# A change to a kernel

A Trainium2 kernel in raw Bass. Each change is traced through the code before it is run; then its result is given, and at the end why.

## The inputs

The reference program's inputs, by name, type and shape:

~~~text
x: float32 [3125, 128]
src: int32 [100000]
dst: int32 [100000]
edge_type_4: int32 [100000]
edge_weight: float32 [100000]
L0_gnn_W1w: float32 [128, 128]
L0_gnn_W1b: float32 [128]
L0_gnn_U1w: float32 [128, 128]
L0_gnn_U1b: float32 [128]
L0_gnn_W2w: float32 [128, 128]
L0_gnn_W2b: float32 [128]
L0_gnn_U2w: float32 [128, 128]
L0_gnn_U2b: float32 [128]
L0_gnn_W3w: float32 [128, 128]
L0_gnn_W3b: float32 [128]
L0_gnn_U3w: float32 [128, 128]
L0_gnn_U3b: float32 [128]
L0_gnn_bn_g: float32 [128]
L0_gnn_bn_b: float32 [128]
L0_gnn_m_w0: float32 [128, 128]
L0_gnn_m_b0: float32 [128]
L0_gnn_m_bng: float32 [128]
L0_gnn_m_bnb: float32 [128]
L0_gnn_m_w1: float32 [128, 128]
L0_gnn_m_b1: float32 [128]
L1_gnn_W: float32 [4, 128, 128]
L1_gnn_attn_src: float32 [4, 4, 32]
L1_gnn_attn_dst: float32 [4, 4, 32]
L1_gnn_bias: float32 [128]
L1_gnn_ln_gamma: float32 [128]
L1_gnn_ln_beta: float32 [128]
L2_gnn_q_w: float32 [128, 128]
L2_gnn_q_b: float32 [128]
L2_gnn_k_w: float32 [128, 128]
L2_gnn_v_w: float32 [128, 128]
L2_gnn_out_w: float32 [128, 128]
L2_gnn_out_b: float32 [128]
L2_gnn_g1: float32 [128]
L2_gnn_b1: float32 [128]
L2_gnn_lin1_w: float32 [512, 128]
L2_gnn_lin1_b: float32 [512]
L2_gnn_lin2_w: float32 [128, 512]
L2_gnn_lin2_b: float32 [128]
L2_gnn_g2: float32 [128]
L2_gnn_b2: float32 [128]
L3_gnn_Wm: float32 [257, 128]
L3_gnn_bm: float32 [128]
L3_gnn_W1: float32 [256, 128]
L3_gnn_b1: float32 [128]
L3_gnn_W2: float32 [128, 128]
L3_gnn_b2: float32 [128]
~~~

## The kernel

This version passes the check below. Parts that the changes do not touch are left out, as marked.

~~~python
from contextlib import ExitStack, contextmanager
import concourse.bass as bass
from concourse import mybir
F32 = mybir.dt.float32
F16 = mybir.dt.float16
BF16 = mybir.dt.bfloat16
I32 = mybir.dt.int32
ALU = mybir.AluOpType
ACT = mybir.ActivationFunctionType
AX = mybir.AxisListType
P = 128
N, D, E = 3125, 128, 100000
# ... lines 13 to 15 left out
HALF = 14
BODY = 2 * HALF
TURNS = 28
# ... lines 19 to 22 left out
RING = 4
# ... lines 24 to 26 left out
GROUP = 3
# ... lines 28 to 33 left out
HOTS = 4
TABS = 4
SLOT = 132
# ... lines 37 to 41 left out
BATCH = FOUND * P
LEAD = 7
assert PLACED % HOTS == 0 and GROUPS % DEEP == 0 and POOLED % TABS == 0 and sum(SIZES) + PER_HALF == HALF and N == 2 * HALF_N + 1
REL, H1, D1 = 4, 4, 32
RH = REL * H1
# ... lines 47 to 68 left out
def spread(ap, axis, shape):
    return ap.unsqueeze(axis).broadcast_to(shape)
def hold(eng, sem, value):
    eng.wait_ge(sem, value)
    eng.nop(nofuse=True)
# ... lines 74 to 76 left out
    def sem(name):
        sems.append(nc.alloc_semaphore(f"{of}_{name}"))
        return sems[-1]
# ... lines 80 to 84 left out
def allocate(nc, ctx):
    m = Memory()
    def sb(name, shape, dt=F32):
        return ctx.enter_context(nc.sbuf_tensor(name, shape, dt))
# ... lines 89 to 121 left out
    m.arena = sb("arena", [P, ARENA])
    m.psum = ctx.enter_context(nc.psum_tensor("psum", [P, 8, 512], F32))
# ... lines 124 to 155 left out
def setup_phase(nc, m, I):
    with phase(nc, "setup_phase") as sem:
        A = Arena(m)
# ... lines 159 to 195 left out
        hot_made = [sem(f"hot_made{h}") for h in range(2)]
# ... lines 197 to 206 left out
        with nc.Block() as block:
            @block.gpsimd
            def _(eng):
# ... lines 210 to 235 left out
                eng.memset(neutral[:, R1 - RH:R1 + D], -BIG).then_inc(const, 1)
# ... lines 237 to 247 left out
            def _(eng):
# ... lines 249 to 260 left out
                eng.dma_start(m.rows2[EP:EP + 1, :], neutral[0:1, R1 - RH - D - H2:R1 - RH + H2]).then_inc(zeroed, 16)
# ... lines 262 to 307 left out
            def _(eng):
# ... lines 309 to 312 left out
                with eng.Fori(0, TURNS) as i:
                    for h in range(2):
                        eng.wait_ge(hot_made[h], 2 * i + 2)
# ... lines 316 to 324 left out
                eng.matmul(ps[:, 5, 0:P], whole.broadcast_to([P, P]), m.ident[:, :], start=True, stop=True).then_inc(whole_done, 1)
# ... lines 326 to 344 left out
            def _(eng):
# ... lines 346 to 364 left out
                with eng.Fori(0, TURNS) as i:
                    for h in range(2):
                        eng.wait_ge(hot_free[h], i + 1)
                        eng.tensor_tensor(hot_lo[h], spread(iota, 1, [P, HALF, P]),
                                          spread(lo[:, bass.ds(i * BODY + h * HALF, HALF)], 2, [P, HALF, P]), ALU.is_equal).then_inc(hot_made[h], 1)
                        eng.tensor_tensor(hot_hi[h], spread(iota[:, 0:NB], 1, [P, HALF, NB]),
                                          spread(hi[:, bass.ds(i * BODY + h * HALF, HALF)], 2, [P, HALF, NB]), ALU.is_equal).then_inc(hot_made[h], 1)
# ... lines 372 to 431 left out
def layer0_edges(nc, m, I):
    with phase(nc, "layer0_edges") as sem:
        A = Arena(m)
# ... lines 435 to 442 left out
        hot = [A(N + 1, dt=BF16)[:, 0:N] for _ in range(HOTS)]
# ... lines 444 to 452 left out
        sums = ps[:, 7, 0:GROUP * SLOT].rearrange("p (k c) -> p k c", c=SLOT)
# ... lines 454 to 459 left out
        weighed = sem("x_weighed")
# ... lines 461 to 463 left out
        hot_made = sem("one_hots_made")
        put = sem("columns_placed")
        ranked = sem("rows_named")
        summed = sem("rows_summed")
# ... lines 468 to 475 left out
        with nc.Block() as block:
            @block.sync
            def _(eng):
# ... lines 479 to 503 left out
                eng.wait_ge(dst_cleared, 16 * (RH // 4))
# ... lines 505 to 525 left out
            def _(eng):
                eng.memset(zeros, 0.0).then_inc(cleared, 1)
                eng.tensor_scalar(order_floor, m.order_w[:, 0:1], 2.5, None, ALU.mult).then_inc(order_set, 1)
                for b in range(DEEP):
                    eng.tensor_copy(xv[b][:, :, D:D + 1], spread(m.order_w[:, 0:1], 1, [P, GROUP, 1])).then_inc(order_set, 1)
                eng.wait_ge(order_set, 1 + DEEP)
                eng.engine_nop().then_inc(passed, POOLED)
                eng.engine_nop().then_inc(carried, 1)
                eng.engine_nop().then_inc(ranked, 1)
                eng.engine_nop().then_inc(eq_made, 1)
# ... lines 536 to 554 left out
                def one_hot(i, n):
                    of, s = (old_marks, placed(n + GROUPS)) if n < 0 else (marks, placed(n))
                    eng.wait_ge(put, i * PLACED + n + 1 + PLACED - HOTS)
                    eng.tensor_scalar(hot[n % HOTS], m.node_ids, of[:, CENTRED, s:s + 1], None, ALU.is_equal).then_inc(hot_made, 1)
                def group(i, g, started):
# ... lines 560 to 569 left out
                    eng.wait_ge(summed, i * GROUPS + g + 1)
                    at, k = grouped(g)[0], len(grouped(g))
                    eng.tensor_tensor(eq[g % DEEP][:, 0:k, :], keys[h][:, at % HALF:at % HALF + k, :],
                                      spread(marks[:, CENTRED, at:at + k], 2, [P, k, P]), ALU.is_equal).then_inc(eq_made, 1)
# ... lines 574 to 583 left out
                def turn(i, started):
# ... lines 585 to 589 left out
                    else:
                        eng.engine_nop().then_inc(staged, 1)
# ... lines 592 to 603 left out
                last = TURNS - 1
# ... lines 605 to 611 left out
            def _(eng):
# ... lines 613 to 615 left out
                eng.nop().then_inc(summed, DEEP)
                eng.nop().then_inc(put, PLACED)
                eng.wait_ge(order_set, 1 + DEEP)
                def place(i, n):
                    eng.wait_ge(hot_made, i * PLACED + n + 1)
# ... lines 621 to 626 left out
                def turn(i, started):
                    for g in range(GROUPS):
                        eng.wait_ge(eq_made, i * GROUPS + g + 2)
                        eng.wait_ge(weighed, i * BODY + grouped(g)[-1] + 2)
# ... lines 631 to 633 left out
                        t.then_inc(summed, 1)
# ... lines 635 to 642 left out
            def _(eng):
                eng.nop().then_inc(weighed, 1)
                eng.nop().then_inc(kept, 1)
                eng.wait_ge(order_set, 1 + DEEP)
                def keep_rows(i, v):
                    i, v = (i - 1, v + GROUPS) if v < 0 else (i, v)
                    k = len(grouped(v))
                    eng.wait_ge(summed, i * GROUPS + v + 1 + DEEP)
                    eng.wait_ge(passed, rows_free(i, v))
                    eng.activation(rows[v][:, 0:k, 0:D + 1], sums[:, 0:k, 0:D + 1], ACT.Copy).then_inc(kept, 1)
# ... lines 653 to 655 left out
                def turn(i, started):
                    eng.wait_ge(weighed, i * BODY + 1)
                    eng.activation(vals, m.val[:, bass.ds(i * BODY, BODY)], ACT.Copy).then_inc(vals_staged, 1)
                    eng.wait_ge(vals_staged, i + 1)
                    for g in range(GROUPS):
                        h, q = g // PER_HALF, g // 2
                        eng.wait_ge(summed, i * GROUPS + g + 1)
                        for k, s in enumerate(grouped(g)):
                            eng.wait_ge(carried, i * BODY + s + 2)
                            eng.activation(xv[g % DEEP][:, k, 0:D], xr[h][:, s % HALF, :], ACT.Copy, scale=vals[:, s:s + 1]).then_inc(weighed, 1)
# ... lines 666 to 669 left out
                        eng.activation(xp[q][:, g % 2, :], xr[h][:, s % HALF, :], ACT.Copy, scale=vals[:, s:s + 1]).then_inc(weighed, 1)
                        if g % 2:
                            eng.wait_ge(weighed, i * BODY + s + 2)
# ... lines 673 to 684 left out
    def __init__(self, eng, sem, start=0):
        self.eng, self.sem, self.n = eng, sem, start
    def put(self, ins):
        ins.then_inc(self.sem, 1)
        self.n += 1
    def wait(self):
        self.eng.wait_ge(self.sem, self.n)
    def then(self, ins):
        self.put(ins)
        self.wait()
# ... lines 695 to 697 left out
    for step in range(len(CHUNKS) + len(stages) - 1):
# ... lines 699 to 701 left out
def layer0_nodes(nc, m, I):
    with phase(nc, "layer0_nodes") as sem:
        A = Arena(m)
# ... lines 705 to 712 left out
        sd_b, scale, shift = A(1), A(1), A(1)
# ... lines 714 to 754 left out
        with nc.Block() as block:
            @block.sync
            def _(eng):
# ... lines 758 to 762 left out
                for b in range(NB):
                    eng.wait_ge(tab_h, b + 1)
                    eng.wait_ge(tab_e, b + 1)
                    eng.dma_start(m.table1.rearrange("(b p r) f -> b p r f", p=P, r=REL)[b], tab[b % TAB_TILES]).then_inc(stored[b % TAB_TILES], 16)
# ... lines 767 to 779 left out
            def _(eng):
# ... lines 781 to 829 left out
                def tables(k):
                    eng.wait_ge(x_k, k + 1)
                    for b in range(*blocks(k)):
# ... lines 833 to 837 left out
                        eng.matmul(ps[:, 6 + b % 2, 0:2 * RH], xb, w_att, start=True, stop=True).then_inc(tab_sum, 1)
# ... lines 839 to 844 left out
            def _(eng):
# ... lines 846 to 863 left out
                for k, (at, n) in enumerate(CHUNKS):
                    eng.activation(hT[:, at:at + n], oT[:, at:at + n], ACT.Relu, bias=shift, scale=scale).then_inc(h_made, 1)
# ... lines 866 to 871 left out
                for k, (at, n) in enumerate(CHUNKS):
                    eng.activation(h2T[:, at:at + n], gT[:, at:at + n], ACT.Relu, bias=shift, scale=scale).then_inc(h2_made, 1)
# ... lines 874 to 889 left out
            def _(eng):
# ... lines 891 to 894 left out
                for k in range(2):
                    v.then(eng.tensor_tensor(fold, m.w_rel[:, :, :].rearrange("p r f -> p (r f)"), attn[:, k, :], ALU.mult))
                    v.then(eng.tensor_reduce(w_att[:, k * RH:(k + 1) * RH], fold.rearrange("p (a d) -> p a d", d=D1), AX.X, ALU.add))
                eng.engine_nop().then_inc(att_made, 1)
                v.then(eng.tensor_tensor(m.xN[:, :, :], m.xN[:, :, :], spread(m.rows[:, ROWS.index("L0_gnn_m_b1"), :], 1, [P, NB, D]), ALU.add))
# ... lines 900 to 912 left out
                def norm(var, root, scaled, g, b):
# ... lines 914 to 917 left out
                    v.then(eng.tensor_tensor(scale, sd_b, c(g), ALU.mult))
                    v.then(eng.tensor_tensor(sd_b, mv_b[:, 0:1], scale, ALU.mult))
# ... lines 920 to 932 left out
                def outputs(k):
# ... lines 934 to 943 left out
                    eng.engine_nop().then_inc(varn, 1)
                def norm_behind(k):
# ... lines 946 to 951 left out
                    eng.engine_nop().then_inc(x_made, 1)
                def scores(k):
                    for b in range(*blocks(k)):
# ... lines 955 to 957 left out
                        sc = ps[:, 6 + b % 2, 0:2 * RH]
                        eng.tensor_copy(tab[b % TAB_TILES][:, :, D:HS], sc[:, 0:RH].rearrange("p (r h) -> p r h", h=H1)).then_inc(tab_e, 1)
                        eng.tensor_copy(ed[:, b, :], sc[:, RH:2 * RH]).then_inc(ed_made, 1)
                in_turns((outputs, None, norm_behind, None, scores))
# ... lines 962 to 964 left out
        self.before = before
# ... lines 966 to 968 left out
COLS = HALF + 1
def maxima_step(eng, step, resets, e, fwd, top, gap):
    n = fwd.shape[1] * COLS
    def flat(t):
        return t.rearrange("p a t -> p (a t)")
    if step == 0:
        return eng.tensor_copy(e[:, :, 0:1], fwd[:, :, HALF:COLS])
    if step == 1:
        return eng.tensor_tensor_scan(flat(fwd), resets[:, 0:n], flat(e), -BIG, ALU.add, ALU.max)
    if step == 2:
        return eng.tensor_tensor_scan(flat(top)[:, ::-1], resets[:, 1:n + 1][:, ::-1], flat(fwd)[:, ::-1], -BIG, ALU.add, ALU.max)
    return eng.scalar_tensor_tensor(out=gap, in0=top, scalar=FLOOR, in1=e, op0=ALU.max, op1=ALU.subtract)
# ... lines 981 to 989 stand in the diff
        states = A(2 * HALF * R1)
# ... lines 991 to 1006 stand in the diff
        all_keeps = [A(RH * COLS) for _ in range(2)]
        resets = [A(RH * COLS + 1) for _ in range(2)]
        hot = [A(HALF, REL) for _ in range(2)]
        idx = [A(HALF, dt=I32) for _ in range(RING)]
        ed_first = A(RH)
        SUM, MAX = REL * D, REL * D + RH
# ... lines 1013 to 1018 stand in the diff
        landed = [sem(f"features_landed{k}") for k in range(RING)]
        stored, rows_free = sem("states_stored"), sem("states_free")
        def nth(i, k):
            return i * RING + k
        def half(i, k):
            return (i + k // RING, k % RING)
        def sums_before(i, k):
            return i * (RING * SUMS1) + (k + 1) * SUMS1
        def weighed_before(i, k):
# ... lines 1028 to 1033 stand in the diff
            return t[:, :, 1:COLS].rearrange("p a t -> p t a")
        with nc.Block() as block:
            @block.sync
            def _(eng):
                for c in range(2):
                    eng.dma_start(ed_all[:, c * T // 2:(c + 1) * T // 2, :], lanes(m.seg_dst)[:, c * T // 2:(c + 1) * T // 2, :]).then_inc(ed_in[c], 16)
                with eng.Fori(0, LOOPS) as i:
                    for k in range(RING):
                        hold(eng, summed, sums_before(i, k) + SUMS1)
                        hold(eng, filled, 2 * nth(i, k) + 4)
                        eng.dma_start(lanes(m.rows1)[:, edges(i, k), :], rows[k % 2]).then_inc(stored, 16)
                        hold(eng, stored, 16 * RING * i + 16 * k + 16)
                        eng.nop().then_inc(rows_free, 1)
            @block.gpsimd
            def _(eng):
                eng.indirect_dma_start(out=ed_first, out_offset=None, in_=m.dst1,
                                       in_offset=bass.IndirectOffsetOnAxis(ap=m.lane_first[:, 0:1], axis=0)).then_inc(ed_first_in, 16)
                with eng.Fori(0, LOOPS) as i:
# ... lines 1052 to 1058 stand in the diff
            @block.scalar
            def _(eng):
                def over_heads(t):
                    return t[:, 0:RH * COLS].rearrange("p (a t) -> p a t", t=COLS)[:, :, 1:COLS]
                def stage_resets(i, k):
                    eng.activation(over_heads(resets[k % 2]), spread(m.reset[:, edges(i, k)], 1, [P, RH, HALF]), ACT.Copy).then_inc(marks, 1)
                def stage_keeps(i, k):
                    eng.activation(over_heads(all_keeps[k % 2]), spread(m.keep[:, edges(i, k)], 1, [P, RH, HALF]), ACT.Copy).then_inc(kept, 1)
                    eng.activation(keeps[k % 2], m.keep[:, edges(i, k)], ACT.Copy).then_inc(kept, 1)
                def fill(k):
                    eng.activation(rows[k % 2][:, :, SUM:MAX], inner(sums[k % 2]), ACT.Copy).then_inc(filled, 1)
                    eng.activation(rows[k % 2][:, :, MAX:R1], inner(top[k]), ACT.Copy).then_inc(filled, 1)
                for k in range(RING):
                    eng.activation(idx[k], m.src_rel[:, k * HALF:(k + 1) * HALF], ACT.Copy).then_inc(staged[k], 1)
                eng.nop().then_inc(masked, RING * MASKED1)
                eng.wait_ge(begun, 8)
                for k in range(2):
                    stage_resets(0, k)
                stage_keeps(0, 0)
                def exponentials(i, k):
                    hold(eng, landed[k], 16 * HALF * (i + 1))
                    eng.activation(idx[k], m.src_rel[:, edges(i, RING + k)], ACT.Copy).then_inc(staged[k], 1)
# ... lines 1081 to 1106 stand in the diff
                eng.wait_ge(summed, sums_before(LOOPS, 0))
                fill(RING - 1)
            @block.vector
            def _(eng):
                f = Steps(eng, begun)
                for h in range(2):
                    f.put(eng.memset(resets[h], -BIG))
                    f.put(eng.memset(all_keeps[h], 0.0))
                    f.put(eng.memset(sums[h], 0.0))
                f.put(eng.memset(fwd, -BIG))
                f.put(eng.memset(top[RING - 1], -BIG))
# ... lines 1118 to 1123 stand in the diff
                    t0, t1 = c * T // 2, (c + 1) * T // 2
                    eng.wait_ge(ed_in[c], 16)
                    if c:
                        eng.wait_ge(ed_steps, RH)
                    for k in range(RH):
                        before = ed_all[:, t0 - 1, k:k + 1] if c else ed_first[:, k:k + 1]
                        eng.tensor_tensor_scan(ed_all[:, t0:t1, k], m.keep[:, t0:t1], ed_all[:, t0:t1, k], before, ALU.mult, ALU.add).then_inc(ed_steps, 1)
                eng.wait_ge(ed_steps, 2 * RH)
                ed4 = ed_all.rearrange("p t (r a) -> p t r a", a=H1)
                eng.tensor_tensor(ed4, ed4, spread(m.other_rel[:, :, :], 3, [P, T, REL, H1]), ALU.add).then_inc(ed_steps, 1)
                eng.wait_ge(ed_steps, 2 * RH + 1)
                f.then(eng.tensor_reduce(ed, ed_all.rearrange("p t (r a) -> p t a r", a=H1), AX.X, ALU.max))
                f.then(eng.memset(rows[1][:, HALF - 1, :], 0.0))
                def score(i, k, step):
                    now = e[:, :, 1:COLS]
                    eng.wait_ge(scored, SCORES1 * nth(i, k) + step + 1)
                    if step == 0:
                        eng.wait_ge(landed[k], 16 * HALF * (i + 1))
                        eng.wait_ge(marks, nth(i, k) + 1)
                        ins = eng.tensor_tensor(score4, feat[k][:, :, D:HS], ed[:, edges(i, k), :], ALU.add)
                    elif step == 1:
                        ins = eng.scalar_tensor_tensor(out=score4, in0=score4, scalar=0.2, in1=score4, op0=ALU.mult, op1=ALU.max)
                    elif step == 2:
                        ins = eng.tensor_tensor(now.rearrange("p (r a) t -> p t r a", a=H1), spread(score4, 2, [P, HALF, REL, H1]),
                                                spread(m.other_rel[:, edges(i, k), :], 3, [P, HALF, REL, H1]), ALU.add)
                    else:
                        ins = maxima_step(eng, step - 3, resets[k % 2], e, fwd, top[k], gap[k % 2])
                    ins.then_inc(scored, 1)
# ... lines 1152 to 1167 stand in the diff
                    row, before = rows[h], rows[1 - h][:, HALF - 1, :]
# ... lines 1169 to 1191 stand in the diff
                    for step in range(SCORES1):
# ... lines 1193 to 1200 stand in the diff
                for k in range(RING):
                    add_up(LOOPS - 1, k, weighs=k + 1 < RING, scores=k + 2 < RING)
                eng.wait_ge(filled, 2 * nth(LOOPS, 0) + 2)
                f.then(eng.tensor_copy(m.lane_end[:, 0:R1], rows[1][:, HALF - 1, :]))
def carry_sums(nc, m, states, chunks, heads):
    with phase(nc, f"carry_sums_{heads}") as sem:
        A = Arena(m)
        W, C, H, DH = chunks * P, chunks, heads, P // heads
        R = W + 2 * C * H
        wide = [A(3, P) for _ in range(C)]
        run = [A(3, P + 1) for _ in range(C)]
        ex = [A(2, P) for _ in range(C)]
        add = [A(2, P) for _ in range(C)]
# ... lines 1214 to 1217 left out
        ps = m.psum
# ... lines 1219 to 1221 left out
        exps_of, exped = sem("exponents"), sem("exponentials")
# ... lines 1223 to 1227 left out
        with nc.Block() as block:
# ... lines 1229 to 1249 left out
            def _(eng):
                for c in range(C):
                    eng.wait_ge(exps_of, c + 1)
                    eng.activation(ex[c], ex[c], ACT.Exp).then_inc(exped, 1)
                eng.wait_ge(merge_of, 1)
                eng.activation(dm, dm, ACT.Exp).then_inc(merge_exp, 1)
            @block.vector
            def _(eng):
                v = Steps(eng, vec)
                end = m.lane_end
                for c in range(C):
                    v.put(eng.tensor_copy(wide[c][:, 0, :], end[:, c * P:(c + 1) * P]))
                    for k in range(2):
                        at = W + k * C * H + c * H
                        v.put(eng.tensor_copy(wide[c][:, 1 + k, :].rearrange("p (a d) -> p a d", d=DH), spread(end[:, at:at + H], 2, [P, H, DH])))
# ... lines 1265 to 1267 left out
                    eng.engine_nop().then_inc(wide_made, 1)
                for c in range(C):
                    eng.wait_ge(turned, c + 1)
                    v.then(eng.tensor_tensor_scan(run[c][:, 2, 1:P + 1], m.whole_neg[:, :], ps[:, c, 2 * P:3 * P], -BIG, ALU.add, ALU.max))
                    v.put(eng.tensor_tensor(ex[c][:, 1, :], ps[:, c, 2 * P:3 * P], run[c][:, 2, 1:P + 1], ALU.subtract))
                    v.then(eng.tensor_tensor(ex[c][:, 0, :], run[c][:, 2, 0:P], m.whole_neg[:, :], ALU.add))
                    v.then(eng.tensor_tensor(ex[c][:, 0, :], ex[c][:, 0, :], run[c][:, 2, 1:P + 1], ALU.subtract))
                    eng.engine_nop().then_inc(exps_of, 1)
                for c in range(C):
                    eng.wait_ge(exped, c + 1)
                    for k in range(2):
                        v.put(eng.tensor_tensor(add[c][:, k, :], ps[:, c, k * P:(k + 1) * P], ex[c][:, 1, :], ALU.mult))
                    v.wait()
                    for k in range(2):
                        v.put(eng.tensor_tensor_scan(run[c][:, k, 1:P + 1], ex[c][:, 0, :], add[c][:, k, :], 0.0, ALU.mult, ALU.add))
                    v.wait()
                    eng.engine_nop().then_inc(run_made, 1)
# ... lines 1285 to 1294 left out
                eng.engine_nop().then_inc(merge_of, 1)
                eng.wait_ge(merge_exp, 1)
                v.put(eng.tensor_tensor(row[:, 0:W].rearrange("p (a d) -> p a d", d=DH), row[:, 0:W].rearrange("p (a d) -> p a d", d=DH),
                                        spread(dm[:, 0, :], 2, [P, C * H, DH]), ALU.mult))
                v.put(eng.tensor_tensor(row[:, W:W + C * H], row[:, W:W + C * H], dm[:, 0, :], ALU.mult))
                for c in range(C):
                    v.put(eng.tensor_tensor(part[:, c * P:(c + 1) * P].rearrange("p (a d) -> p a d", d=DH),
                                            ps[:, 4 + c, 0:P].rearrange("p (a d) -> p a d", d=DH),
                                            spread(dm[:, 1, c * H:(c + 1) * H], 2, [P, H, DH]), ALU.mult))
# ... lines 1304 to 1308 left out
                eng.engine_nop().then_inc(merged, 1)
def layer1_nodes(nc, m, I):
    with phase(nc, "layer1_nodes") as sem:
        A = Arena(m)
        SUM, MAX = REL * D, REL * D + RH
# ... lines 1314 to 1333 left out
        expo, exped = sem("exponents"), sem("exponentials")
# ... lines 1335 to 1340 left out
        with nc.Block() as block:
# ... lines 1342 to 1386 left out
            def _(eng):
                def exponentials(k):
                    b0, b1 = blocks(k)
                    eng.wait_ge(expo, k + 1)
                    eng.activation(fac[:, b0:b1, :], fac[:, b0:b1, :], ACT.Exp).then_inc(exped, 1)
# ... lines 1392 to 1412 left out
            def _(eng):
                v = Steps(eng, vec)
                scale = float(D2) ** -0.5
# ... lines 1416 to 1422 left out
                def moments(n, k):
# ... lines 1424 to 1429 left out
                    eng.engine_nop().then_inc(varn[n], 1)
                def relations(k):
                    b0, b1 = blocks(k)
                    f, d, yk = fac[:, b0:b1, :], den[:, b0:b1, :], y[:, b0:b1, :]
                    eng.wait_ge(exped, k + 1)
# ... lines 1435 to 1456 left out
                def norm_behind(k):
# ... lines 1458 to 1463 left out
                    eng.engine_nop().then_inc(x_made, 1)
                def queries(k):
                    b0, b1 = blocks(k)
                    eng.wait_ge(qkv_sum, k + 1)
                    eng.scalar_tensor_tensor(out=q2[:, b0:b1, :], in0=ps[:, 2 + k % 2, 0:CHUNKS[k][1]].rearrange("p (b f) -> p b f", f=D), scalar=scale,
                                             in1=spread(q_bias, 1, [P, b1 - b0, D]), op0=ALU.mult, op1=ALU.add).then_inc(q_made, 1)
# ... lines 1470 to 1473 left out
def layer2_edges(nc, m, I):
    with phase(nc, "layer2_edges") as sem:
        A = Arena(m)
# ... lines 1477 to 1482 left out
        gap = [A(H2, COLS) for _ in range(2)]
        ex = [A(H2, COLS) for _ in range(2)]
# ... lines 1485 to 1493 left out
        scored, summed = sem("score_steps"), sem("sum_steps")
        exped, filled = sem("exponentials"), sem("state_columns_filled")
# ... lines 1496 to 1504 left out
        def sums_before(i, k):
            return i * (RING * SUMS2) + (k + 1) * SUMS2
        def edges(i, k):
            return bass.ds(i * (RING * HALF) + k * HALF, HALF)
        with nc.Block() as block:
# ... lines 1510 to 1539 left out
            def _(eng):
                def stage_marks(k, at):
                    eng.activation(resets[k % 2][:, 0:H2 * COLS].rearrange("p (a t) -> p a t", t=COLS)[:, :, 1:COLS],
                                   spread(m.reset[:, at], 1, [P, H2, HALF]), ACT.Copy).then_inc(marks, 1)
# ... lines 1544 to 1549 left out
                with eng.Fori(0, LOOPS) as i:
                    for k in range(RING):
# ... lines 1552 to 1555 left out
                        eng.activation(ex[h], gap[h], ACT.Exp, scale=-1.0).then_inc(exped, 1)
# ... lines 1557 to 1560 left out
                        eng.wait_ge(exped, i * RING + k + 1)
                        eng.activation(rows[h][:, :, SUM:MAX], ex[h][:, :, 1:COLS].rearrange("p a t -> p t a"), ACT.Copy).then_inc(filled, 1)
                        eng.activation(rows[h][:, :, MAX:R2], top[h][:, :, 1:COLS].rearrange("p a t -> p t a"), ACT.Copy).then_inc(filled, 1)
            @block.vector
            def _(eng):
# ... lines 1566 to 1572 left out
                for k in range(RING):
                    eng.engine_nop().then_inc(free[k], 1)
                eng.engine_nop().then_inc(rows_free, 2)
                eng.engine_nop().then_inc(carried, 1)
                eng.engine_nop().then_inc(scored, 1)
                eng.engine_nop().then_inc(summed, SUMS2)
                eng.wait_ge(q_first, 16)
                def half(i, k):
                    return (i + k // RING, k % RING)
# ... lines 1582 to 1599 left out
                def add_up(i, k, scores=True, carries=True):
# ... lines 1601 to 1603 left out
                    eng.wait_ge(exped, i * RING + k + 1)
# ... lines 1605 to 1635 left out
def layer2_nodes(nc, m, I):
    with phase(nc, "layer2_nodes") as sem:
        A = Arena(m)
# ... lines 1639 to 1647 left out
        ex = A(2, NB * H2)
# ... lines 1649 to 1651 left out
        sd_b, scale, shift = A(1), A(1), A(1)
# ... lines 1653 to 1666 left out
        expo, exped = sem("exponents"), sem("exponentials")
# ... lines 1668 to 1677 left out
        with nc.Block() as block:
# ... lines 1679 to 1755 left out
            def _(eng):
                def exponentials(k):
                    b0, b1 = blocks(k)
                    eng.wait_ge(expo, k + 1)
                    eng.activation(ex[:, :, b0 * H2:b1 * H2], ex[:, :, b0 * H2:b1 * H2], ACT.Exp).then_inc(exped, 1)
# ... lines 1761 to 1768 left out
                for k, (at, n) in enumerate(CHUNKS):
                    eng.activation(bT[:, at:at + n], sT[:, at:at + n], ACT.Identity, bias=shift, scale=scale).then_inc(b_made, 1)
# ... lines 1771 to 1779 left out
                for k, (at, n) in enumerate(CHUNKS):
                    eng.activation(sT[:, at:at + n], sT[:, at:at + n], ACT.Identity, bias=shift, scale=scale).then_inc(b2_made, 1)
# ... lines 1782 to 1797 left out
            def _(eng):
# ... lines 1799 to 1806 left out
                def exponents(k):
# ... lines 1808 to 1813 left out
                    eng.engine_nop().then_inc(expo, 1)
                def values(k):
                    b0, b1 = blocks(k)
                    d, a, own_values = den[:, b0:b1, :], aN[:, b0:b1, :], kvn[:, b0:b1, D:2 * D]
                    eng.wait_ge(exped, k + 1)
# ... lines 1819 to 1830 left out
                def sums(k):
# ... lines 1832 to 1864 left out
                def outputs(k):
# ... lines 1866 to 1875 left out
                    eng.engine_nop().then_inc(varn, 1)
                def norm_behind(k):
# ... lines 1878 to 1883 left out
                    eng.engine_nop().then_inc(x_made, 1)
# ... lines 1885 to 1887 left out
def layer3_edges(nc, m, I):
    with phase(nc, "layer3_edges") as sem:
        A = Arena(m)
        feat = [A(HALF, D) for _ in range(2)]
# ... lines 1892 to 1896 left out
        hot = [A(BATCH, dt=BF16) for _ in range(NB)]
# ... lines 1898 to 1910 left out
        keys_in, hot_made, hot_used = sem("keys_landed"), sem("one_hots_made"), sem("one_hots_used")
# ... lines 1912 to 1914 left out
        summed, weighed, scanned = sem("messages_summed"), sem("found_messages_made"), sem("maxima_made")
# ... lines 1916 to 1919 left out
        with nc.Block() as block:
# ... lines 1921 to 1958 left out
            def _(eng):
# ... lines 1960 to 1971 left out
                def scale(i, h, n):
                    eng.wait_ge(summed, 2 * i + h + 1)
# ... lines 1974 to 1994 left out
            def _(eng):
# ... lines 1996 to 1998 left out
                with eng.Fori(1, TURNS) as i:
                    for b in range(NB):
                        eng.wait_ge(hot_made, i * NB - NB + min(b + LEAD, NB))
# ... lines 2002 to 2007 left out
                    eng.wait_ge(weighed, i * FOUND - FOUND + 1)
# ... lines 2009 to 2012 left out
            def _(eng):
                f = Steps(eng, begun)
                f.then(eng.memset(rows[1][:, HALF - 1, :], -BIG))
                eng.engine_nop().then_inc(weighed, 1)
                eng.engine_nop().then_inc(scanned, 1)
                eng.engine_nop().then_inc(summed, 1)
# ... lines 2019 to 2026 left out
                def one_hot(k, b):
                    eng.wait_ge(keys_in, 16 * k)
                    eng.wait_ge(hot_used, k * NB - NB + b + 1)
                    eng.tensor_scalar(hot[b], keys, block_ids[:, b:b + 1], None, ALU.is_equal).then_inc(hot_made, 1)
# ... lines 2031 to 2036 left out
                def half(i, h, n, before, hots):
                    eng.wait_ge(landed[h], 16 * before)
                    eng.wait_ge(scaled, 2 * i + h + 1)
                    eng.wait_ge(scanned, i * BODY + h * HALF + 1)
                    eng.tensor_tensor(msg[:, 0:n, :], feat[h][:, 0:n, :], scaled_w[:, 0:n, :], ALU.add).then_inc(summed, 1)
                    if n < HALF:
                        eng.wait_ge(turned, i + 1)
                    for j in range(n, HALF):
                        s = h * HALF + j
                        eng.scalar_tensor_tensor(out=msg[:, j, :], in0=m.edge_w[:, :], scalar=vals[:, s:s + 1],
                                                 in1=rows_found[:, j - n, :], op0=ALU.mult, op1=ALU.add).then_inc(weighed, 1)
                    eng.wait_ge(summed, 2 * i + h + 2)
                    for j in range(HALF):
                        s = h * HALF + j
                        eng.wait_ge(scanned, i * BODY + s + 1)
                        if j == 0 and not (isinstance(i, int) and i == 0):
                            eng.wait_ge(stored[h], 16 * i)
                        if j == n:
                            eng.wait_ge(weighed, i * FOUND + 1)
                        eng.scalar_tensor_tensor(out=rows[h][:, j, :], in0=rows[h][:, j - 1, :] if j else rows[1 - h][:, HALF - 1, :],
                                                 scalar=resets[:, s:s + 1], in1=msg[:, j, :], op0=ALU.add, op1=ALU.max).then_inc(scanned, 1)
                        if j < len(hots):
                            one_hot(*hots[j])
# ... lines 2060 to 2069 left out
                last = TURNS - 1
# ... lines 2071 to 2075 left out
def layer3_nodes(nc, m, I, result):
    with phase(nc, "layer3_nodes") as sem:
        A = Arena(m)
# ... lines 2079 to 2098 left out
        with nc.Block() as block:
# ... lines 2100 to 2155 left out
            def _(eng):
# ... lines 2157 to 2165 left out
                def root(k):
                    first, last = blocks(k)
                    eng.wait_ge(varn, k + 1)
                    eng.activation(sd_n[:, first:last], mv_n[:, first:last, 1], ACT.Sqrt, bias=m.eps[:, 0:1]).then_inc(rootn, 1)
                in_turns((turned, relu, None, root))
            @block.vector
            def _(eng):
# ... lines 2173 to 2176 left out
                eng.engine_nop().then_inc(l_made, 1)
# ... lines 2178 to 2180 left out
                for k in range(NCH):
                    b0, b1 = blocks(k)
                    eng.wait_ge(d_sum, k + 1)
                    eng.tensor_tensor(own[:, b0:b1, :], ps[:, 2 + k % 2, 0:CHUNKS[k][1]].rearrange("p (b f) -> p b f", f=D),
                                      spread(r("L3_gnn_bm"), 1, [P, b1 - b0, D]), ALU.add).then_inc(d_made, 1)
                eng.wait_ge(d_made, NCH)
                v.then(eng.tensor_tensor(m.xN[:, :, :], m.xN[:, :, :], spread(r("L3_gnn_b2"), 1, [P, NB, D]), ALU.add))
                def aggregate(k):
# ... lines 2189 to 2192 left out
                    eng.tensor_tensor(a, a, spread(m.has[:, b0:b1], 2, [P, b1 - b0, D]), ALU.mult).then_inc(a_made, 1)
                def outputs(k):
# ... lines 2195 to 2204 left out
                    eng.engine_nop().then_inc(varn, 1)
                def norm(k):
# ... lines 2207 to 2212 left out
                    eng.engine_nop().then_inc(x_made, 1)
# ... lines 2214 to 2242 left out
    arrays, I, outs = {}, {}, []
# ... lines 2244 to 2246 left out
        I[name] = nc.dram_tensor(f"in_{name}_dram", a.shape, _mybir.dt.from_np(a.dtype), kind="ExternalInput").ap()
# ... lines 2248 to 2254 left out
~~~

## The check

Each version is built for the chip and then run in the instruction-level simulator with its race detector on. The run must end, and the outputs must be finite and agree with the reference within bounds. A version can fail by a data race, a semaphore race, a deadlock, NaN or inf, wrong values, a read of memory that it has not written, or a refusal by the build. The simulator fills memory that was never written with NaN and refuses most reads of bytes that still belong to an earlier tile.

## Change 1, to the kernel above

~~~diff
--- before.py
+++ after.py
@@ -981,9 +981,13 @@
 SCORES1 = 3 + 4
 OLD1 = 3
 SUMS1 = OLD1 + HALF
-BY_DVE = 9
-MASKED1 = REL * HALF - BY_DVE
-WEIGHED1 = 3
+BY_DVE = 3
+BY_ACT = HALF - BY_DVE
+SPREAD_AHEAD = 2
+BANKS = 8
+MASKED1 = REL * BY_ACT
+WEIGHED1 = 2
+assert RING * HALF % BANKS == 0 and SCORES1 + WEIGHED1 <= BY_ACT - SPREAD_AHEAD
 def layer1_edges(nc, m, I):
     with phase(nc, "layer1_edges") as sem:
         A = Arena(m)
@@ -991,16 +995,15 @@
         rows = [states[:, h * HALF * R1:(h + 1) * HALF * R1].rearrange("p (t f) -> p t f", f=R1) for h in range(2)]
         ed_all = states[:, 0:T * RH].rearrange("p (t f) -> p t f", f=RH)
         ed = A(T, H1)
-        apart = A(HALF, REL * D)
         feat = [A(HALF, HS) for _ in range(RING - 1)]
         W = HALF * HS
         feat.append(m.xT[:, 0:W].rearrange("p (t f) -> p t f", f=HS))
         e, fwd, *top = ([m.xT[:, W + k * RH * COLS:W + (k + 1) * RH * COLS].rearrange("p (a t) -> p a t", t=COLS) for k in range(5)]
                         + [A(RH, COLS)])
         gap = [A(RH, COLS) for _ in range(2)]
-        ex = [A(RH, COLS) for _ in range(2)]
+        ex = [A(RH, COLS) for _ in range(RING)]
         sums = [A(RH, COLS) for _ in range(2)]
-        weight = A(HALF, H1)
+        weight = A(BY_ACT, H1)
         score4 = A(HALF, H1)
         old = m.lane_end[:, 0:REL * D]
         keeps = [A(HALF) for _ in range(2)]
@@ -1013,6 +1016,7 @@
         ed_in, ed_first_in = [sem(f"dst_scores_landed{c}") for c in range(2)], sem("first_scores_landed")
         begun, ed_steps = sem("buffers_begun"), sem("dst_scores_steps")
         scored, weighed, summed = sem("score_steps"), sem("weight_steps"), sem("sum_steps")
+        spread_out = sem("columns_spread")
         exped, hot_made, masked, filled = sem("exponentials"), sem("relations_staged"), sem("features_apart"), sem("state_columns_filled")
         marks, kept = sem("resets_staged"), sem("keeps_staged")
         staged = [sem(f"indices_staged{k}") for k in range(RING)]
@@ -1028,6 +1032,10 @@
             return i * (RING * WEIGHED1) + (RING + k) * WEIGHED1
         def masked_before(i, k):
             return i * (RING * MASKED1) + (RING + k) * MASKED1
+        def spread_before(i, k):
+            return i * (RING * BY_DVE) + (RING + k) * BY_DVE
+        def apart(k, t):
+            return m.psum[:, (k * HALF + t) % BANKS, :]
         def edges(i, k):
             return bass.ds(i * (RING * HALF) + k * HALF, HALF)
         def inner(t):
@@ -1052,7 +1060,7 @@
                     for k in range(RING):
                         hold(eng, staged[k], i + 1)
                         hold(eng, masked, masked_before(i, k) - (RING - 1) * MASKED1)
-                        hold(eng, weighed, weighed_before(i, k) - (RING - 1) * WEIGHED1)
+                        hold(eng, spread_out, spread_before(i, k) - (RING - 1) * BY_DVE)
                         for j in range(HALF):
                             eng.indirect_dma_start(out=feat[k][:, j, :], out_offset=None, in_=m.table1,
                                                    in_offset=bass.IndirectOffsetOnAxis(ap=idx[k][:, j:j + 1], axis=0)).then_inc(landed[k], 16)
@@ -1081,26 +1089,26 @@
                     hold(eng, scored, SCORES1 * nth(i, k) + SCORES1 + 1)
                     hold(eng, masked, masked_before(i, k) - MASKED1)
                     eng.activation(hot[k % 2], m.other_rel[:, edges(i, k), :], ACT.Relu, bias=m.ones[:, 0:1]).then_inc(hot_made, 1)
-                    eng.activation(ex[k % 2], gap[k % 2], ACT.Exp, scale=-1.0).then_inc(exped, 1)
+                    eng.activation(ex[k], gap[k % 2], ACT.Exp, scale=-1.0).then_inc(exped, 1)
                     stage_resets(*half(i, k + 2))
-                def set_apart(i, k, ts):
-                    for t in ts:
-                        eng.wait_ge(summed, sums_before(i, k) - SUMS1 + OLD1 + t + 1)
-                        for r in range(REL - (t < BY_DVE)):
-                            eng.activation(apart[:, t, r * D:(r + 1) * D], feat[k][:, t, 0:D], ACT.Copy, scale=hot[k % 2][:, t, r:r + 1]).then_inc(masked, 1)
+                def set_apart(i, k):
+                    for t in range(BY_ACT):
+                        eng.wait_ge(summed, sums_before(i, k) + (t - BANKS + 1 + OLD1 if t >= BANKS else t - BANKS + HALF + 1 + OLD1 - SUMS1))
+                        for r in range(REL):
+                            eng.activation(apart(k, t)[:, r * D:(r + 1) * D], feat[k][:, t, 0:D], ACT.Copy, scale=hot[k % 2][:, t, r:r + 1]).then_inc(masked, 1)
                 def turn(i, last):
                     for k in range(RING):
                         eng.wait_ge(hot_made, nth(i, k) + 1)
-                        eng.wait_ge(weighed, weighed_before(i, k) + 2)
-                        set_apart(i, k, range(HALF // 2))
-                        if k + 1 < RING or not last:
-                            exponentials(*half(i, k + 1))
-                        set_apart(i, k, range(HALF // 2, HALF))
+                        eng.wait_ge(weighed, weighed_before(i, k) + WEIGHED1)
+                        set_apart(i, k)
+                        if k + 2 < RING or not last:
+                            exponentials(*half(i, k + 2))
                         hold(eng, summed, sums_before(i, k))
-                        stage_keeps(*half(i, k + 1))
                         eng.wait_ge(rows_free, nth(i, k) + 1)
                         fill((k - 1) % RING)
-                exponentials(0, 0)
+                        stage_keeps(*half(i, k + 1))
+                for k in range(2):
+                    exponentials(0, k)
                 with eng.Fori(0, LOOPS - 1) as i:
                     turn(i, False)
                 turn(LOOPS - 1, True)
@@ -1118,6 +1126,7 @@
                 eng.engine_nop().then_inc(rows_free, 3)
                 eng.engine_nop().then_inc(scored, 1)
                 eng.engine_nop().then_inc(weighed, RING * WEIGHED1)
+                eng.engine_nop().then_inc(spread_out, RING * BY_DVE)
                 eng.engine_nop().then_inc(summed, SUMS1)
                 eng.wait_ge(ed_first_in, 16)
                 for c in range(2):
@@ -1152,16 +1161,16 @@
                 def weigh(i, k, step):
                     if step == 0:
                         eng.wait_ge(exped, nth(i, k) + 1)
-                        eng.tensor_reduce(weight, ex[k % 2][:, :, 1:COLS].rearrange("p (r a) t -> p t a r", a=H1), AX.X, ALU.add).then_inc(weighed, 1)
-                    elif step > 1:
-                        eng.wait_ge(weighed, weighed_before(i, k) + step)
-                        eng.wait_ge(hot_made, nth(i, k) + 1)
-                        eng.tensor_tensor(apart[:, 0:BY_DVE, (REL - 1) * D:], feat[k][:, 0:BY_DVE, 0:D],
-                                          hot[k % 2][:, 0:BY_DVE, REL - 1:REL].broadcast_to([P, BY_DVE, D]), ALU.mult).then_inc(weighed, 1)
+                        eng.tensor_reduce(weight, ex[k][:, :, 1:1 + BY_ACT].rearrange("p (r a) t -> p t a r", a=H1), AX.X, ALU.add).then_inc(weighed, 1)
                     else:
                         eng.wait_ge(weighed, weighed_before(i, k) + 1)
-                        by_head = feat[k][:, :, 0:D].rearrange("p t (a d) -> p t a d", d=D1)
-                        eng.tensor_tensor(by_head, by_head, spread(weight, 3, [P, HALF, H1, D1]), ALU.mult).then_inc(weighed, 1)
+                        by_head = feat[k][:, 0:BY_ACT, 0:D].rearrange("p t (a d) -> p t a d", d=D1)
+                        eng.tensor_tensor(by_head, by_head, spread(weight, 3, [P, BY_ACT, H1, D1]), ALU.mult).then_inc(weighed, 1)
+                def spread_column(i, k, t):
+                    by_head = feat[k][:, t, 0:D].rearrange("p (a d) -> p a d", d=D1)
+                    by_weight = ex[k][:, :, 1 + t].rearrange("p (r a) -> p r a", a=H1)
+                    eng.tensor_tensor(apart(k, t).rearrange("p (r a d) -> p r a d", a=H1, d=D1), spread(by_head, 1, [P, REL, H1, D1]),
+                                      spread(by_weight, 3, [P, REL, H1, D1]), ALU.mult).then_inc(spread_out, 1)
                 def add_up(i, k, weighs=True, scores=True):
                     v = LoopSteps(eng, summed, sums_before(i, k))
                     h = k % 2
@@ -1169,23 +1178,24 @@
                     eng.wait_ge(rows_free, nth(i, k) + 2)
                     eng.wait_ge(kept, 2 * nth(i, k) + 2)
                     v.put(eng.tensor_tensor(old.rearrange("p (a d) -> p a d", d=D1), before[:, 0:SUM].rearrange("p (a d) -> p a d", d=D1),
-                                            ex[h][:, :, 0:1].broadcast_to([P, RH, D1]), ALU.mult))
+                                            ex[k][:, :, 0:1].broadcast_to([P, RH, D1]), ALU.mult))
                     v.wait()
-                    v.then(eng.tensor_tensor(ex[h][:, :, 0], ex[h][:, :, 0], sums[1 - h][:, :, HALF], ALU.mult))
-                    v.put(eng.tensor_tensor_scan(sums[h].rearrange("p a t -> p (a t)"), all_keeps[h], ex[h].rearrange("p a t -> p (a t)"), 0.0, ALU.mult, ALU.add))
+                    v.then(eng.tensor_tensor(ex[k][:, :, 0], ex[k][:, :, 0], sums[1 - h][:, :, HALF], ALU.mult))
+                    v.put(eng.tensor_tensor_scan(sums[h].rearrange("p a t -> p (a t)"), all_keeps[h], ex[k].rearrange("p a t -> p (a t)"), 0.0, ALU.mult, ALU.add))
                     for j in range(HALF):
-                        eng.wait_ge(masked, masked_before(i, k) + REL * (j + 1) - min(j + 1, BY_DVE))
-                        if j == 0:
-                            eng.wait_ge(weighed, weighed_before(i, k) + WEIGHED1)
+                        if j < BY_ACT:
+                            eng.wait_ge(masked, masked_before(i, k) + REL * (j + 1))
+                        else:
+                            eng.wait_ge(spread_out, spread_before(i, k) + j + 1 - BY_ACT)
                         v.wait()
                         v.put(eng.scalar_tensor_tensor(out=row[:, j, 0:SUM], in0=row[:, j - 1, 0:SUM] if j else old, scalar=keeps[h][:, j:j + 1],
-                                                       in1=apart[:, j, :], op0=ALU.mult, op1=ALU.add))
+                                                       in1=apart(k, j), op0=ALU.mult, op1=ALU.add))
                         if scores and j < SCORES1:
                             score(*half(i, k + 2), j)
-                        if weighs and j == BY_DVE:
-                            weigh(*half(i, k + 1), 2)
-                        if scores and j >= HALF - 2:
-                            weigh(*half(i, k + 2), j - (HALF - 2))
+                        if weighs and SCORES1 <= j < SCORES1 + WEIGHED1:
+                            weigh(*half(i, k + 1), j - SCORES1)
+                        if BY_ACT <= j + SPREAD_AHEAD < HALF:
+                            spread_column(i, k, j + SPREAD_AHEAD)
                     v.wait()
                     assert v.n == SUMS1
                 for k in range(2):
@@ -1193,8 +1203,6 @@
                         score(0, k, step)
                 for step in range(WEIGHED1):
                     weigh(0, 0, step)
-                for step in range(2):
-                    weigh(0, 1, step)
                 with eng.Fori(0, LOOPS - 1) as i:
                     for k in range(RING):
                         add_up(i, k)
~~~

### Trace

1. Hunks in order.
- Constants: BY_DVE=3, BY_ACT=11, SPREAD_AHEAD=2, BANKS=8, MASKED1=44, WEIGHED1=2, plus an assert.
- Buffers: SBUF `apart` goes, `ex` grows from 2 to 4, `weight` shrinks to 11 rows.
- New semaphore `spread_out`.
- New helpers `spread_before`, and `apart(k, t)`, which is PSUM bank (14k+t)%8.
- Gpsimd gather: the `weighed` hold becomes a `spread_out` hold.
- ScalarE: `ex[k]`; `set_apart` for columns 0..10 into PSUM with new waits; exponentials run two halves ahead; `stage_keeps` follows `fill`; prologue runs exponentials(0,0) and (0,1).
- VectorE: initial `spread_out`; `weigh` has two steps on 11 columns; `spread_column` is new; `add_up` has new waits and placement; the weigh(0,1) prologue goes.

2. Build facts. The assert gives 56 % 8 = 0 and 7+2 <= 11-2 = 9, true. `apart(k, t)` is [P, 512] fp32, exactly one 2 KiB bank, and REL*D = 4*128 = 512. SBUF loses 14*512*4 = 28672 bytes per partition and gains 2*16*15*4 = 1920, so space shrinks.

3. Operands. ScalarE and VectorE may both write 4-byte data to PSUM. The accumulate takes `in0` from SBUF and `in1` from PSUM, so there is one PSUM input; the Trainium skill's PSUM page allows at most one. `spread_column` has out [P,4,4,32], `by_head` broadcast on axis 1, and `by_weight` [P,4,4] broadcast on axis 3. Both inputs are SBUF with no partition offset. No printed block in this phase runs GpSimd compute or DMA on PSUM. Legal.

4. Can ScalarE overwrite a bank that VectorE still reads? Number columns s = 56i+14k+t; the earlier tenant is s-8. `summed` starts at 17 and each half adds 3 old steps and 14 columns. For t=8 the wait is sums_before+0+1+3, which is column 0 of the same half done. For t=10 it is +6, column 2. For t=0 it is sums_before+(-8+14+1+3-17) = -7 from sums_before, which is previous-half column 6 (position 10 of 17). That is exactly s-8. For t=5 (s-8 = column 11, a VectorE column) it is -2, position 15, column 11. On half (0,0) the value for t=0..7 is 10..17, covered by the initial 17. From k=3 to k=0 of the next trip, 56 % 8 = 0 keeps the arithmetic. Every reuse waits for completion of the reader, so the bank collision rule is met.

5. VectorE's own writes: columns 11, 12, 13 are issued at j = 9, 10, 11 and replace columns 3, 4, 5. Those were read at j=3..5 and `v.wait()` at each later j requires them complete. Their ScalarE writes were complete through `masked`. The next ScalarE tenant of those banks is t=5, 6, 7 of the next half, closed in step 4. The reads at j=11..13 wait spread_before+1..+3; `spread_out` begins at 12 and spread_before(0,0)=12. Exact.

6. `masked`: starts at 176, masked_before(0,0)=176, and column j waits +4(j+1), up to +44 at j=10. ScalarE adds 44 per half. Agrees.

7. Is feat reuse safe without the `weighed` hold? Gather n needs `masked` through half n-4 and `spread_out` through n-4 (for (0,3): 21-9 = 12, initial). The in-place scaling of n-4 precedes its masks, since ScalarE waits weighed_before+2 before `set_apart`. The score read of feat precedes the exponentials that precede `set_apart`. The spread columns read unscaled feat under `spread_out`. The removed hold is implied.

8. `ex[k]` reuse: exponentials(n+4) runs in turn n+2 after `set_apart(n+2)`, whose t=10 wait demands sums_before(n+2)+6, so add_up(n) is done, including the spreads its last columns waited for. Reading: weigh(n) waits exped >= n+1 before any other VectorE read of `ex[k]`. In-place change touches column 0 only; spread reads 1+t.

9. `hot[k%2]`: exponentials(n+2) holds masked_before(n+2)-44, which is everything through half n, just issued on ScalarE. VectorE no longer reads `hot`. `gap[n%2]` is rewritten by score(n+2) in add_up(n); weigh(n) in add_up(n-1) already waited for exped(n). `resets` is restaged only after `scored` for its half. `marks` reaches n+3 through exponentials(n), the value score(n+2) needs.

10. `weight` is one buffer. Does step 0 of n+1 overwrite it while step 1 of n reads it? Step 0 is at j=7 of add_up(n), after a `masked` wait at j=0, and those masks needed weighed_before(n)+2. Step 1 of n is complete.

11. Deadlock, half n. `set_apart(n)` needs weigh(n), at j=7, 8 of add_up(n-1), which needs exponentials(n) from turn n-2. Exponentials(n+2) needs scores at j=0..6 of add_up(n); these need columns 0..6, already issued, and landed(n+2), whose gather needs only halves through n-2. add_up(n) needs `kept` 2n+2 from the end of turn n-1, itself after `summed` through add_up(n-2), rows_free >= n (initial 3) and fill. rows_free >= n+2 needs half n-2 stored, whose fill is in that same turn n-1. No edge points back. At half 0: scores (0,0) and (0,1) use resets staged up front, exponentials(0,0) follow, weigh(0,0) runs, add_up starts; weigh(0,1) has exponentials(0,1). Last trip: k=0, 1 issue halves 2, 3, and weigh stops at k=3. Counts end evenly.

12. Moving `stage_keeps` behind `fill`: the dummy fill(3) of turn 0 reads sums[1], which the scan of add_up(0,1) writes. rows_free starts at 3 and so does not order it. `kept` >= 4 now does: that staging is later on ScalarE's strict-FIFO queue than the fill. Keep buffers are rewritten after hold on sums_before(n), when add_up(n-1) is done. The move supplies the order.

13. Values: a scaled-and-masked column equals feat times the sum of `ex` over relations, kept at the own relation. The spread uses `ex` per relation. They agree if `ex` is zero elsewhere. The definition of `other_rel` is left out, but adding it to the scores, taking relu(x+1) as the mask, and the old summing over relations all imply a large negative off-relation entry; with FLOOR in `gap` its exponential is zero. Uninitialised reads: `gap` and `ex` are written over all 15 columns, and every bank is written before its first read.

14. Weighing up: no fault was found. The riskiest new access is ScalarE writing a PSUM bank beside VectorE reads and writes, closed by `eng.wait_ge(summed, sums_before(i, k) + (t - BANKS + 1 + OLD1 if t >= BANKS ...))`, which names column s-8 exactly. The semaphore total after one addition is not visible. The forecast is a pass.

Verdict before the run: it passes the check (chance of passing: 88 in 100).

### Result

The version passed the check. It also gave the right result on a Trainium2 chip.

## Why change 1 passed

A near version failed with a data race:

~~~text
RaceCondition: Single-core race (core 0)
WRITE(arena) without proper synchronization with prior op READ(arena) which is Activation instruction #1512, but this WRITE is only synchronized with Activation instructions through #1511.
Prior Instruction I-4013 : ACT Activation wait:S[layer1_edges_states_free]>=R[Activation_tmp_3869] out=[dt.float32@arena_set+8128:[[35040, 128], [544, 14], [1, 16]]] in=[dt.float32@arena_set+25833:[[35040, 128], [1, 14], [15, 16]], 0, 1, 0] func=ActivationFunctionType.Copy  update:S[layer1_edges_state_columns_filled]++1
[cut]
~~~

From that version to this one:

~~~diff
--- before.py
+++ after.py
@@ -1105,7 +1105,7 @@
                             exponentials(*half(i, k + 2))
                         hold(eng, summed, sums_before(i, k))
-                        stage_keeps(*half(i, k + 1))
                         eng.wait_ge(rows_free, nth(i, k) + 1)
                         fill((k - 1) % RING)
+                        stage_keeps(*half(i, k + 1))
                 for k in range(2):
                     exponentials(0, k)
~~~

The easiest place to break is turn 0's `fill((k - 1) % RING)`: `fill(3)` reads `sums[1]`, which the scan of add_up(0,1) rewrites. `rows_free` cannot order that pair: add_up(0,1) waits for 3, and `eng.engine_nop().then_inc(rows_free, 3)` supplies 3 at once. For later turns the store's chain through `filled` does order it.

`stage_keeps(*half(i, k + 1))` now stands after `fill`. add_up(0,1) waits `kept` >= 2*1+2 = 4: two from the prologue's staging, two from turn 0's. ScalarE's queue is strict FIFO (PSUM page), so both fill reads precede the second pair.

In the near version the staging came first. Its message names an Activation reading with [step, count] pairs `[1, 14], [15, 16]`, the shape of `inner(sums[...])`, updating the filled semaphore, as #1512, with synchronization only through #1511, likely the second staging activation. The output offset 8128 = 7616 + 512 likely means `rows[1]`. The writer is not named; the scan of add_up(0,1) is likely.

The earlier kernel had the old order too, but there add_up(0,0) called `weigh(*half(i, k + 2), j - (HALF - 2))`, whose wait on `exped` >= 3 needed exponentials(0,2), issued in turn 1 after that fill. The rule comes from the code and the message.

The trace in hindsight. The forecast was right. Step 12 decided it: it names the dummy `fill(3)`, `sums[1]`, the useless initial 3 of `rows_free`, and `kept` >= 4. Step 14 ranked the PSUM bank reuse as riskiest, while the near run broke at step 12's place; step 4's counts still recount correctly (t=0 waits for -7, t=5 for -2, t=8 for +4). Step 13 rested on the left-out definition of `other_rel`; the right result, in the simulator and on the chip, settles that doubt for this data. Step 12 did not say what protected the pair before the change. The near version on a chip: not run.

To carry over. When work is moved between turns of a software pipeline, check the first trip's dummy reads of a reused buffer: an initial semaphore credit may satisfy the usual wait, so something else must order the write after the read, here a counted increment that comes after the read on the reader's queue.
